# Prologue start-up: modulation weights loaded in parts, the modulation row product reordered, and block normalisation split into a statistics step and a scale step

A Trainium2 kernel in raw Bass, reviewed for correctness before it was run.

## The reference

~~~python
import numpy as np
import jax
import jax.numpy as jnp
def _softmax(x, axis=-1):
    return jax.nn.softmax(x, axis=axis)
def _gelu(x):
    return jax.nn.gelu(x, approximate=True)
def _silu(x):
    return jax.nn.silu(x)
def _sigmoid(x):
    return jax.nn.sigmoid(x)
def _layernorm(x, axis=-1, eps=1e-05):
    m = jnp.mean(x, axis=axis, keepdims=True)
    v = jnp.var(x, axis=axis, keepdims=True)
    return (x - m) / jnp.sqrt(v + eps)
def _scatter_add(tgt, idx, src, axis=0):
    return tgt.at[idx].add(src)
def _segment_sum(src, seg, n):
    return jax.ops.segment_sum(src, seg, n)
kernel_name = 'mk_pixart_seq_d1_seqx_r2_338e10'
def setup_inputs(seed: int=0):
    np.random.seed(seed)
    _w = jnp.asarray
    def _rec_inputs():
        import jax
        import jax.numpy as jnp
        _rk = jax.random.key(seed)
        x = -0.0003929 + 0.9999 * jax.random.normal(jax.random.fold_in(_rk, 1), (1, 4096, 512), jnp.float32)
        _lenS = 4096 - jax.random.randint(jax.random.fold_in(_rk, 7), (1,), 0, max(1, 4096 // 4) + 1, jnp.int32)
        _lenS2 = 3202 - jax.random.randint(jax.random.fold_in(_rk, 8), (1,), 0, max(1, 3202 // 4) + 1, jnp.int32)
        _ctx_1024P = jax.random.normal(jax.random.fold_in(_rk, 11), (1, 16, 512), jnp.float32)
        _ctx_1024c = jax.random.dirichlet(jax.random.fold_in(_rk, 511), 0.3 * jnp.ones((16,), jnp.float32), (1, 3202))
        _ctx_1024t = jnp.einsum('bsk,bkd->bsd', _ctx_1024c, _ctx_1024P)
        _ctx_1024t = _ctx_1024t * jax.lax.rsqrt(jnp.mean(jnp.square(_ctx_1024t)) + 1e-12) * 0.953939
        ctx_1024 = -1.39393e-06 + 0.999914 * (_ctx_1024t + 0.3 * jax.random.normal(jax.random.fold_in(_rk, 611), (1, 3202, 512), jnp.float32))
        cond_1024 = -0.00920427 + 1.00102 * jax.random.normal(jax.random.fold_in(_rk, 12), (1, 512), jnp.float32)
        return (x, ctx_1024, cond_1024)
    x, ctx_1024, cond_1024 = _rec_inputs()
    def _L0_xcond_setup():
        import jax, jax.numpy as jnp
        import numpy as np
        EPS = 1e-05
        def _ada_ln(x, c, W_ss, b_ss):
            mu = jnp.mean(x, axis=-1, keepdims=True)
            var = jnp.mean((x - mu) ** 2, axis=-1, keepdims=True)
            h = (x - mu) / jnp.sqrt(var + EPS)
            ss = jax.nn.silu(c) @ W_ss + b_ss
            scale, bias = jnp.split(ss, 2, axis=-1)
            return (1.0 + scale)[:, None, :] * h + bias[:, None, :]
        key = jax.random.key(seed)
        ks = jax.random.split(key, 12)
        B, Lq, Lkv, H = (8, 1024, 256, 512)
        s = 0.02
        return {'x_q': jax.random.normal(ks[0], (B, Lq, H), jnp.float32), 'x_kv': jax.random.normal(ks[1], (B, Lkv, H), jnp.float32), 't_vec': jax.random.normal(ks[2], (B, H), jnp.float32), 'Wq': jax.random.normal(ks[3], (H, H), jnp.float32) * s, 'bq': jnp.zeros((H,), jnp.float32), 'Wkv': jax.random.normal(ks[4], (H, 2 * H), jnp.float32) * s, 'bkv': jnp.zeros((2 * H,), jnp.float32), 'Wp': jax.random.normal(ks[5], (H, H), jnp.float32) * s, 'bp': jnp.zeros((H,), jnp.float32), 'Wss_q': jax.random.normal(ks[6], (H, 2 * H), jnp.float32) * s, 'bss_q': jnp.zeros((2 * H,), jnp.float32), 'Wss_kv': jax.random.normal(ks[7], (H, 2 * H), jnp.float32) * s, 'bss_kv': jnp.zeros((2 * H,), jnp.float32)}
    _L0_xcond_all = _L0_xcond_setup()
    _L0_xcond_in = {k: v for k, v in _L0_xcond_all.items() if k in ('Wq', 'bq', 'Wkv', 'bkv', 'Wp', 'bp', 'Wss_q', 'bss_q', 'Wss_kv', 'bss_kv')}
    del _L0_xcond_all
    return {'x': x, 'ctx_1024': ctx_1024, 'cond_1024': cond_1024, 'L0_xcond_Wq': _L0_xcond_in['Wq'], 'L0_xcond_bq': _L0_xcond_in['bq'], 'L0_xcond_Wkv': _L0_xcond_in['Wkv'], 'L0_xcond_bkv': _L0_xcond_in['bkv'], 'L0_xcond_Wp': _L0_xcond_in['Wp'], 'L0_xcond_bp': _L0_xcond_in['bp'], 'L0_xcond_Wss_q': _L0_xcond_in['Wss_q'], 'L0_xcond_bss_q': _L0_xcond_in['bss_q'], 'L0_xcond_Wss_kv': _L0_xcond_in['Wss_kv'], 'L0_xcond_bss_kv': _L0_xcond_in['bss_kv']}
def reference(x, ctx_1024, cond_1024, L0_xcond_Wq, L0_xcond_bq, L0_xcond_Wkv, L0_xcond_bkv, L0_xcond_Wp, L0_xcond_bp, L0_xcond_Wss_q, L0_xcond_bss_q, L0_xcond_Wss_kv, L0_xcond_bss_kv):
    import jax
    import jax.numpy as jnp
    def _L0_xcond_ref(x_q, x_kv, t_vec, Wq, bq, Wkv, bkv, Wp, bp, Wss_q, bss_q, Wss_kv, bss_kv):
        import jax, jax.numpy as jnp
        import numpy as np
        EPS = 1e-05
        def _ada_ln(x, c, W_ss, b_ss):
            mu = jnp.mean(x, axis=-1, keepdims=True)
            var = jnp.mean((x - mu) ** 2, axis=-1, keepdims=True)
            h = (x - mu) / jnp.sqrt(var + EPS)
            ss = jax.nn.silu(c) @ W_ss + b_ss
            scale, bias = jnp.split(ss, 2, axis=-1)
            return (1.0 + scale)[:, None, :] * h + bias[:, None, :]
        B, Lq, H = x_q.shape
        Lkv = x_kv.shape[1]
        nh = 16
        dh = H // nh
        xq = _ada_ln(x_q, t_vec, Wss_q, bss_q)
        xkv = _ada_ln(x_kv, t_vec, Wss_kv, bss_kv)
        q = (xq @ Wq + bq).reshape(B, Lq, nh, dh)
        kv = (xkv @ Wkv + bkv).reshape(B, Lkv, 2, nh, dh)
        k = kv[:, :, 0]
        v = kv[:, :, 1]
        scores = jnp.einsum('bqhd,bkhd->bhqk', q, k) / jnp.sqrt(jnp.float32(dh))
        attn = jax.nn.softmax(scores, axis=-1)
        out = jnp.einsum('bhqk,bkhd->bqhd', attn, v).reshape(B, Lq, H)
        return x_q + (out @ Wp + bp)
    x = _L0_xcond_ref(x, ctx_1024, cond_1024, L0_xcond_Wq, L0_xcond_bq, L0_xcond_Wkv, L0_xcond_bkv, L0_xcond_Wp, L0_xcond_bp, L0_xcond_Wss_q, L0_xcond_bss_q, L0_xcond_Wss_kv, L0_xcond_bss_kv)
    return x
_drawn_inputs = setup_inputs
def setup_inputs(seed=0):
    import zlib
    import numpy as np
    out = dict(_drawn_inputs(seed))
    spreads = {'L0_xcond_bq': (0.0, 2.0),
     'L0_xcond_bkv': (0.0, 0.1),
     'L0_xcond_bp': (0.0, 0.1),
     'L0_xcond_bss_q': (0.0, 0.8),
     'L0_xcond_bss_kv': (0.0, 0.354)}
    factors = {'L0_xcond_Wq': 6.683, 'L0_xcond_Wss_q': 8.0}
    for name, (base, spread) in spreads.items():
        noise = np.random.default_rng([zlib.crc32(name.encode()), seed]).standard_normal(out[name].shape)
        drawn = base * np.exp(spread * noise) if base else spread * noise
        out[name] = jnp.asarray(drawn.astype(out[name].dtype))
    for name, factor in factors.items():
        out[name] = (out[name] * factor).astype(out[name].dtype)
    return out
~~~

## The kernel before

This version passed the check below.

Parts that the change does not touch are left out, as marked.

~~~python
from contextlib import ExitStack
import concourse.bass as bass
from concourse import mybir
P = 128
F32 = mybir.dt.float32
F32R = mybir.dt.float32r
I32 = mybir.dt.int32
ALU = mybir.AluOpType
ACT = mybir.ActivationFunctionType
AX_X = mybir.AxisListType.X
RMAX = bass.bass_isa.ReduceOp.max
ds = bass.ds
EPS = 1e-5
NH = 16
SHIFT_OK_SUM = 1e25
SHIFT_OK_RECIP = 1e20
def cross_attention(nc, x, ctx, cond, Wq, bq, Wkv, bkv, Wp, bp, Wss_q, bss_q, Wss_kv, bss_kv, out):
    _, LQ, H = x.shape
    LKV = ctx.shape[1]
    DH = H // NH
    FT = H // P
    HG = P // DH
    NG = NH // HG
    QB = 512
    NB = LQ // QB
    TPB = QB // P
    NT = LKV // P
    TAIL = LKV - NT * P
    CT = 5
    NC = NT // CT
    KB = -(-LKV // QB)
    KP = KB * QB
    RING = 3
    PR = 5
    ADDS = NT - 1
    LAST = NG - 1
    ITEMS = 2 * NT + 1
    UNITS = NG * NB
    SCALE = float(DH) ** -0.5
    SEL = P + TAIL
# ... lines 41 to 43 left out
    q_dram = nc.dram_tensor("q_split", [2, H, LQ], F32).ap()
    k_dram = nc.dram_tensor("k_split", [2, H, KP], F32).ap()
    v_dram = nc.dram_tensor("v_full", [KP, H], F32).ap()
    xt_dram = nc.dram_tensor("ctx_t", [H, KP], F32).ap()
    xb_dram = nc.dram_tensor("x_bias", [LQ, H], F32).ap()
    o_dram = nc.dram_tensor("o_sums", [H, LQ], F32).ap()
    l_dram = nc.dram_tensor("l_sums", [NH, LQ], F32).ap()
    r_dram = nc.dram_tensor("l_recip", [NH, LQ], F32).ap()
    START = 64
# ... lines 53 to 56 left out
    flag = outer.enter_context(nc.sbuf_tensor("flag", [1, 1], I32))
    flag_ready = outer.enter_context(nc.semaphore("flag_ready"))
# ... lines 59 to 61 left out
    def prologue():
        with ExitStack() as st:
            def sb(name, shape, dt=F32):
                return st.enter_context(nc.sbuf_tensor(name, shape, dt))
            def sem(name):
                return st.enter_context(nc.semaphore(name))
# ... lines 68 to 73 left out
            silu_c = sb("silu_c", [P, FT])
            wss = [sb(f"wss{i}", [P, FT, 2 * H]) for i in range(2)]
            bss = sb("bss", [1, 2, 2 * H])
            ss_row = sb("ss_row", [1, 2, 2 * H])
            mod = sb("mod", [P, 2, 2 * FT])
            wq = sb("wq", [P, FT, H])
            wk0 = sb("wk0", [P, FT, P])
            wv0 = sb("wv0", [P, FT, P])
            bq_c = sb("bq_c", [P, FT])
            bk_c = sb("bk_c", [P, FT])
            bv0_b = sb("bv0_b", [P, TPB, P])
            bp_b = sb("bp_b", [P, H])
            xin = [sb(f"xin{i}", [P, TPB, H]) for i in range(2)]
            hn = [sb(f"hn{i}", [P, TPB, H]) for i in range(2)]
            xt = [sb(f"xt{i}", [P, FT, QB]) for i in range(2)]
            hi = [sb(f"hi{i}", [P, FT, QB], F32R) for i in range(2)]
            lo = [sb(f"lo{i}", [P, FT, QB], F32R) for i in range(2)]
            vs = sb("vs", [P, TPB, P])
            xb = sb("xb", [P, TPB, H])
            stats = sb("stats", [P, TPB, 6])
            aggr = sb("aggr", [P, TPB, 2])
            var_eps = sb("var_eps", [P, TPB])
            minus_half = sb("minus_half", [P, TPB])
            rstd = sb("rstd", [P, TPB])
            bank = st.enter_context(nc.psum_tensor("bank", [P, 8, 512], F32))
            consts = sem("consts")
            cond_in = sem("cond_in")
            wss_in = [sem(f"wss_in{w}") for w in range(2)]
            bp_in = sem("bp_in")
            weights_in = sem("weights_in")
            silu_step = sem("silu_step")
            ss_done = sem("ss_done")
            ss_rows = sem("ss_rows")
            ss_cols = sem("ss_cols")
            mod_ready = sem("mod_ready")
            first_in = [sem(f"first_in{i}") for i in range(2)]
            x_in = [sem(f"x_in{i}") for i in range(2)]
            hi_ready = sem("hi_ready")
            rstd_ready = sem("rstd_ready")
            xb_ready = sem("xb_ready")
            wait_carrier = sem("wait_carrier")
            sp_carrier = sem("sp_carrier_p")
            stat_step = sem("stat_step")
            h_ready = sem("h_ready")
            t_ready = sem("t_ready")
            xt_ready = sem("xt_ready")
            proj_done = sem("proj_done")
            lo_ready = sem("lo_ready")
            v_ready = sem("v_ready")
            xb_out = sem("xb_out")
            xt_out = [sem(f"xt_out{i}") for i in range(2)]
            split_out = [sem(f"split_out{i}") for i in range(2)]
            v_out = sem("v_out")
            from_start = [stat_step, h_ready, t_ready, xt_ready, proj_done, lo_ready, v_ready, v_out, xb_out]
            from_start += split_out + xt_out
            class Blk:
                def __init__(self, half, off, kv, last=False):
                    self.half, self.off, self.kv, self.last = half, off, kv, last
                    self.n = 2 * half + off
# ... lines 133 to 139 left out
            N_ALL = NB + KB
            def ahead(b, d):
                if isinstance(b.half, int):
                    n = b.n + d
                    return Blk(n // 2, n % 2, n >= NB, n == N_ALL - 1) if n < N_ALL else None
                return Blk(b.half, b.off + d, b.kv)
            def blocks(eng):
                with eng.Fori(0, NB // 2 - 1) as i:
                    yield Blk(i, 0, False)
                    yield Blk(i, 1, False)
                yield Blk(NB // 2 - 1, 0, False)
                yield Blk(NB // 2 - 1, 1, False)
                with eng.Fori(NB // 2, (N_ALL - 3) // 2) as i:
                    yield Blk(i, 0, True)
                    yield Blk(i, 1, True)
                for n in range(N_ALL - 3, N_ALL):
                    yield Blk(n // 2, n % 2, True, n == N_ALL - 1)
            with nc.Block() as block:
                @block.sync
                def _(sp):
                    def first_load(b):
                        sp.dma_start(xin[b][:, :, :], x2[b * QB:(b + 1) * QB, :].rearrange("(j p) f -> p j f", p=P)
                                     ).then_inc(first_in[b], 16)
                    sp.dma_start(cond_c[:, :], cond[0].rearrange("(t p) -> p t", p=P),
                                 allow_slow_non_contiguous=True).then_inc(cond_in, 16)
                    for w, (weight, bias) in enumerate(((Wss_q, bss_q), (Wss_kv, bss_kv))):
                        sp.dma_start(wss[w][:, :, :], weight.rearrange("(t p) n -> p t n", p=P)).then_inc(wss_in[w], 16)
                        sp.dma_start(bss[:, w, :], bias.rearrange("(a n) -> a n", a=1)).then_inc(wss_in[w], 16)
                        if w == 0:
                            sp.dma_start(bp_b[:, :], bp.rearrange("(a n) -> a n", a=1)
                                         .broadcast_to([P, H])).then_inc(bp_in, 16)
                        first_load(w)
                    for b in blocks(sp):
                        cols = ds(b.token0(), QB)
                        if b.kv:
                            sp.wait_ge(xt_ready, START + FT * (b.n + 1))
                            sp.dma_start(xt_dram[:, cols].rearrange("(t p) q -> p t q", p=P),
                                         xt[b.par][:, :, :]).then_inc(xt_out[b.par], 16)
                        dst = (k_dram if b.kv else q_dram)[:, 0:b.m_tiles * P, :]
                        sp.wait_ge(lo_ready, START + b.splits + b.m_tiles)
                        sp.sem_inc(sp_carrier, 1)
                        for part, tile in ((0, hi), (1, lo)):
                            sp.dma_start(dst[part, :, cols].rearrange("(t p) q -> p t q", p=P),
                                         tile[b.par][:, 0:b.m_tiles, :].bitcast(F32)).then_inc(split_out[b.par], 16)
                        if b.kv:
                            sp.wait_ge(v_ready, START + b.n - NB + 1)
                            sp.dma_start(v_dram[cols, 0:P].rearrange("(j p) f -> p j f", p=P),
                                         vs[:, :, :]).then_inc(v_out, 16)
                    for par in range(2):
                        sp.wait_ge(split_out[par], START + 32 * ((N_ALL + 1 - par) // 2))
                        sp.wait_ge(xt_out[par], START + 16 * ((KB + 1 - par) // 2))
                    sp.wait_ge(v_out, START + 16 * KB)
                    sp.wait_ge(xb_out, START + 16 * NB)
                @block.gpsimd
                def _(pool):
# ... lines 195 to 203 left out
                        nc.gpsimd.tensor_tensor(rstd[:, :], var_eps[:, :], minus_half[:, :],
                                                ALU.pow).then_inc(rstd_ready, 1)
                    def load(b):
                        pool.wait_ge(h_ready, START + b.n - 1)
                        src = ctx2 if b.kv else x2
                        full = 1 if b.last else TPB
                        pool.dma_start(xin[b.par][:, 0:full, :],
                                     src[ds(b.token0(), P * full), :].rearrange("(j p) f -> p j f", p=P)
                                     ).then_inc(x_in[b.par], 16)
                        if b.last:
                            pool.dma_start(xin[b.par][0:TAIL, full, :], ctx2[NT * P:LKV, :]).then_inc(x_in[b.par], 16)
                    inverse_deviation(Blk(0, 0, False))
                    for first, end, kv in ((1, NB // 2, False), (NB // 2, N_ALL // 2, True)):
                        with pool.Fori(first, end) as half:
                            load(Blk(half, 0, kv))
                            inverse_deviation(Blk(half - 1, 1, kv))
                            load(Blk(half, 1, kv))
                            inverse_deviation(Blk(half, 0, kv))
                    load(Blk(N_ALL // 2, 0, True, True))
                    inverse_deviation(Blk(N_ALL // 2 - 1, 1, True))
                    inverse_deviation(Blk(N_ALL // 2, 0, True, True))
                @block.tensor
                def _(pe):
                    pe.wait_ge(silu_step, 4)
                    for w in range(2):
                        pe.wait_ge(wss_in[w], 32)
                        for half in range(2):
                            for k in range(FT):
                                mm = nc.tensor.matmul(bank[0:1, 2 * w + half, :], silu_c[:, k:k + 1],
                                                      wss[w][:, k, half * H:(half + 1) * H],
                                                      start=(k == 0), stop=(k == FT - 1))
                        mm.then_inc(ss_done, 1)
                    pe.wait_ge(consts, 4)
                    for w in range(2):
                        pe.wait_ge(ss_rows, w + 1)
                        for c in range(2 * FT):
                            col = 2 * FT * w + c
                            mm = nc.tensor.matmul(bank[:, 4, col:col + 1], ss_row[0:1, w, c * P:(c + 1) * P],
                                                  one1[0:1, 0:1], start=True, stop=True)
                    mm.then_inc(ss_cols, 1)
                    def transposes(b):
                        pe.wait_ge(h_ready, START + b.n + 1)
                        for f in range(FT):
                            pe.wait_ge(xt_ready, START + FT * (b.n - 1) + f + 1)
                            for j in range(TPB):
                                mm = nc.tensor.transpose(bank[:, f, j * P:(j + 1) * P],
                                                         hn[b.par][:, j, f * P:(f + 1) * P], ident[:, :])
                            mm.then_inc(t_ready, 1)
                    transposes(Blk(0, 0, False))
                    pe.wait_ge(weights_in, 16 * (5 + TPB))
                    for b in blocks(pe):
                        if ahead(b, 1):
                            transposes(ahead(b, 1))
                        pe.wait_ge(xt_ready, START + FT * (b.n + 1))
                        if not b.kv:
                            for m in range(FT):
                                pe.wait_ge(lo_ready, START + FT * (b.n - 1) + m + 1)
                                for k in range(FT):
                                    mm = nc.tensor.matmul(bank[:, 4 + m, :], wq[:, k, m * P:(m + 1) * P],
                                                          xt[b.par][:, k, :], start=(k == 0), stop=(k == FT - 1))
                                mm.then_inc(proj_done, 1)
                        else:
                            pe.wait_ge(lo_ready, START + b.splits - 1)
                            pe.wait_ge(v_ready, START + b.n - NB - 1)
                            for k in range(FT):
                                mm = nc.tensor.matmul(bank[:, 4 + 2 * b.par, :], wk0[:, k, :], xt[b.par][:, k, :],
                                                      start=(k == 0), stop=(k == FT - 1))
                            mm.then_inc(proj_done, 1)
                            for j in range(TPB):
                                for k in range(FT):
                                    mm = nc.tensor.matmul(bank[:, 5 + 2 * b.par, j * P:(j + 1) * P],
                                                          xt[b.par][:, k, j * P:(j + 1) * P], wv0[:, k, :],
                                                          start=(k == 0), stop=(k == FT - 1))
                            mm.then_inc(proj_done, 1)
                @block.scalar
                def _(act):
                    act.wait_ge(cond_in, 16)
                    nc.scalar.activation(silu_e[:, :], cond_c[:, :], ACT.Exp, scale=-1.0).then_inc(silu_step, 1)
                    act.wait_ge(wss_in[0], 32)
                    act.dma_start(wq[:, :, :], Wq.rearrange("(t p) n -> p t n", p=P)).then_inc(weights_in, 16)
                    act.dma_start(bq_c[:, :], bq.rearrange("(t p) -> p t", p=P),
                                  allow_slow_non_contiguous=True).then_inc(weights_in, 16)
                    for w, col in ((wk0, 0), (wv0, H)):
                        act.dma_start(w[:, :, :],
                                      Wkv[:, col:col + P].rearrange("(t p) n -> p t n", p=P)).then_inc(weights_in, 16)
                    act.dma_start(bk_c[:, :], bkv[0:H].rearrange("(t p) -> p t", p=P),
                                  allow_slow_non_contiguous=True).then_inc(weights_in, 16)
                    for j in range(TPB):
                        act.dma_start(bv0_b[:, j, :], bkv[H:H + P].rearrange("(a n) -> a n", a=1)
                                      .broadcast_to([P, P])).then_inc(weights_in, 16)
                    def modulate(b):
                        first_kv = isinstance(b.n, int) and b.n == NB
                        act.wait_ge(proj_done, START + b.results - (2 if b.kv and not first_kv else FT))
                        if b.kv:
                            act.wait_ge(xt_out[b.par], START + 16 * (b.use - NB // 2))
                        w = 1 if b.kv else 0
                        for f in range(FT):
                            act.wait_ge(t_ready, START + FT * b.n + f + 1)
                            nc.scalar.activation(xt[b.par][:, f, :], bank[:, f, :], ACT.Identity,
                                                 scale=mod[:, w, f:f + 1],
                                                 bias=mod[:, w, FT + f:FT + f + 1]).then_inc(xt_ready, 1)
                    def store_residual(b):
                        act.wait_ge(xb_ready, b.n + 1)
                        act.dma_start(xb_dram[ds(b.token0(), QB), :].rearrange("(j p) f -> p j f", p=P),
                                     xb[:, :, :]).then_inc(xb_out, 16)
                    store_residual(Blk(0, 0, False))
                    act.wait_ge(mod_ready, 1)
                    act.wait_ge(weights_in, 16 * (5 + TPB))
                    modulate(Blk(0, 0, False))
                    for b in blocks(act):
                        if ahead(b, 1):
                            modulate(ahead(b, 1))
                            if not ahead(b, 1).kv:
                                store_residual(ahead(b, 1))
                        bias = bk_c if b.kv else bq_c
                        act.wait_ge(split_out[b.par], START + 32 * b.use)
                        for m in range(b.m_tiles):
                            act.wait_ge(proj_done, START + b.results + m + 1)
                            src = bank[:, 4 + (2 * b.par if b.kv else m), :]
                            nc.scalar.activation(hi[b.par][:, m, :], src, ACT.Identity,
                                                 bias=bias[:, m:m + 1]).then_inc(hi_ready, 1)
                @block.vector
                def _(dve):
                    dve.wait_ge(silu_step, 1)
                    nc.vector.tensor_scalar_add(silu_d[:, :], silu_e[:, :], 1.0).then_inc(silu_step, 1)
                    dve.wait_ge(silu_step, 2)
                    nc.vector.reciprocal(silu_r[:, :], silu_d[:, :]).then_inc(silu_step, 1)
                    dve.wait_ge(silu_step, 3)
                    nc.vector.tensor_tensor(silu_c[:, :], silu_r[:, :], cond_c[:, :], ALU.mult).then_inc(silu_step, 1)
                    def normalise(b):
                        tiles = range(TPB)
                        if isinstance(b.n, int) and b.n < 2:
                            dve.wait_ge(first_in[b.n], 16)
                        else:
                            dve.wait_ge(x_in[b.par], 16 * b.use + (16 if b.last else 0))
                        dve.wait_ge(t_ready, START + FT * (b.n - 1))
                        for j in tiles:
                            i = nc.vector.bn_stats(stats[:, j, :], xin[b.par][:, j, :])
                        i.then_inc(stat_step, 1)
                        dve.wait_ge(stat_step, START + 3 * b.n + 1)
                        dve.sem_inc(wait_carrier, 1)
                        for j in tiles:
                            i = nc.vector.bn_aggr(aggr[:, j, :], stats[:, j, :])
                        i.then_inc(stat_step, 1)
                        dve.wait_ge(stat_step, START + 3 * b.n + 2)
                        nc.vector.tensor_scalar_add(var_eps[:, :], aggr[:, :, 1], EPS).then_inc(stat_step, 1)
                        if not b.kv:
                            dve.wait_ge(xb_out, START + 16 * b.n)
                            for j in tiles:
                                i = nc.vector.tensor_tensor(xb[:, j, :], xin[b.par][:, j, :], bp_b[:, :], ALU.add)
                            i.then_inc(xb_ready, 1)
                        dve.wait_ge(rstd_ready, b.n + 1)
                        for j in tiles:
                            i = nc.vector.tensor_scalar(hn[b.par][:, j, :], xin[b.par][:, j, :], aggr[:, j, 0:1],
                                                        rstd[:, j:j + 1], ALU.subtract, ALU.mult)
                        i.then_inc(h_ready, 1)
                    dve.wait_ge(bp_in, 16)
                    normalise(Blk(0, 0, False))
                    for w in range(2):
                        dve.wait_ge(ss_done, w + 1)
                        dve.wait_ge(wss_in[w], 32)
                        nc.vector.tensor_tensor(ss_row[0:1, w, :],
                                                bank[0:1, 2 * w:2 * w + 2, :].rearrange("p a n -> p (a n)"),
                                                bss[0:1, w, :], ALU.add).then_inc(ss_rows, 1)
                    normalise(Blk(0, 1, False))
                    dve.wait_ge(weights_in, 16 * (5 + TPB))
                    dve.wait_ge(ss_cols, 1)
                    cols = bank[:, 4, 0:4 * FT].rearrange("p (w c) -> p w c", w=2)
                    nc.vector.tensor_scalar_add(mod[:, :, 0:FT], cols[:, :, 0:FT], 1.0)
                    nc.vector.tensor_copy(mod[:, :, FT:2 * FT], cols[:, :, FT:2 * FT]).then_inc(mod_ready, 1)
                    for b in blocks(dve):
                        if ahead(b, 2):
                            normalise(ahead(b, 2))
                        bias = bk_c if b.kv else bq_c
                        for m in range(b.m_tiles):
                            dve.wait_ge(hi_ready, b.splits + m + 1)
                            src = bank[:, 4 + (2 * b.par if b.kv else m), :]
                            nc.vector.scalar_tensor_tensor(out=lo[b.par][:, m, :], in0=src, scalar=bias[:, m:m + 1],
                                                           in1=hi[b.par][:, m, :].bitcast(F32),
                                                           op0=ALU.add, op1=ALU.subtract).then_inc(lo_ready, 1)
                        if b.kv:
                            dve.wait_ge(v_out, START + 16 * (b.n - NB))
                            dve.wait_ge(proj_done, START + b.results + 2)
                            nc.vector.tensor_tensor(vs[:, :, :].rearrange("p j f -> p (j f)"), bank[:, 5 + 2 * b.par, :],
                                                    bv0_b[:, :, :].rearrange("p j f -> p (j f)"),
                                                    ALU.add).then_inc(v_ready, 1)
    def attention_and_check():
        with ExitStack() as st:
            def sb(name, shape, dt=F32):
                return st.enter_context(nc.sbuf_tensor(name, shape, dt))
            def sem(name):
                return st.enter_context(nc.semaphore(name))
# ... lines 396 to 437 left out
            ring = st.enter_context(nc.psum_tensor("ring", [P, 2 * RING, 512], F32))
            o_ps = st.enter_context(nc.psum_tensor("o_ps", [P, 512], F32))
            l_ps = st.enter_context(nc.psum_tensor("l_ps", [P, 512], F32))
# ... lines 441 to 493 left out
            AT_L = 4
            AT_K = 7
            V_STEPS = (18, 18, 18, 19, 19, 19, 20, 20, 21, 21, 22, 22, 23, 23, 24, 24)
            AT_Y = (0, 9, 14, 19)
            AT_SAMPLE = 18
# ... lines 499 to 553 left out
            TASK_W = 16 * (3 + TPB)
# ... lines 555 to 562 left out
            def store_k(sp, T):
                cols = ds(T.b * QB, QB)
                rows = ds((T.g + 1) * P, P)
                sp.wait_ge(lo_done, START + T.t + 1)
                sp.dma_start(k_dram[0, rows, cols], k_hi).then_inc(k_out, 16)
                sp.dma_start(k_dram[1, rows, cols], k_lo).then_inc(k_out, 16)
            def store_v(sp, T):
                cols = ds(T.b * QB, QB)
                rows = ds((T.g + 1) * P, P)
                sp.wait_ge(v_done, START + T.t + 1)
                sp.dma_start(v_dram[cols, rows].rearrange("(j p) f -> p j f", p=P), v_st).then_inc(v_out, 16)
            def load_xy(sp, b, half):
                sp.wait_ge(y_out[half], START + 16 * b)
# ... lines 576 to 582 left out
            def invert(sp, b, groups):
                cols, heads = ds(b * QB, QB), groups * HG
                rows = heads * P // NH
                sp.wait_ge(l_out, START + 16 * (LAST * NB + b + (1 if groups == NG else 0)))
                sp.dma_start(l_blk[0:rows, :], l_dram[0:heads, cols].rearrange("h (a q) -> h a q", a=P // NH)
                             ).then_inc(l_blk_in, 16)
                sp.wait_ge(r_blk_done, b + 1)
                sp.dma_start(r_dram[0:heads, cols].rearrange("h (a q) -> h a q", a=P // NH), r_blk[0:rows, :]
                             ).then_inc(r_blk_out, 16)
            def fetch(sp, b, groups):
# ... lines 593 to 602 left out
            def transfers(sp):
# ... lines 604 to 633 left out
                U = [Unit(LAST, b // 2, b % 2) for b in range(NB)]
# ... lines 635 to 672 left out
            def exact_transfers(sp):
                with sp.Fori(0, NG) as g:
                    G = g + NG
# ... lines 676 to 702 left out
            def pe_run(pe, first_G, exact):
                def scores(U, n, first):
# ... lines 705 to 713 left out
                    if n == ITEMS - 1:
# ... lines 715 to 719 left out
                        if exact:
                            for h in range(HG):
                                mm = nc.tensor.matmul(ring[:, bank, :], tail_of(row_tail, h), m_row[0:1, h, :],
                                                      start=False, stop=(h == HG - 1))
                    else:
                        t, pair = divmod(n, 2)
                        if U.starts_group and not exact and pair == 0 and t % CT == 0 and t > 0:
                            pe.wait_ge(k_in[t // CT], 80 * (U.G + 1))
                        for i in range(2):
# ... lines 729 to 731 left out
                            if exact:
                                mm = nc.tensor.matmul(ring[:, bank + i, :], row1[0:1, :], m_row[0:1, h, :],
                                                      start=False, stop=True)
                    mm.then_inc(s_ready, 1)
                def weigh(U, t):
# ... lines 737 to 739 left out
                    for h in range(HG):
                        cols = slice(h * DH, (h + 1) * DH)
                        mm = nc.tensor.matmul(o_ps[cols, :], vg[:, t, cols], pt[t % PR][:, h, :],
                                              start=(t == 0), stop=False, skip_group_check=True)
                    mm.then_inc(pv_done, 1)
                def weigh_tail(U):
                    pe.wait_ge(e_done, scores_done(U, ITEMS - 1))
                    nc.tensor.matmul(o_ps[:, :], vt[:, :], pt_tail[U.par][:, :], start=False, stop=True,
                                     skip_group_check=True).then_inc(o_ready, 1)
                def denominators(U, steps=(0, 1)):
                    for step in steps:
                        if step == 0:
                            pe.wait_ge(l_taken, START + U.u)
                            pe.wait_ge(p_added, START + ADDS * (U.u + 1))
                            for h in range(HG):
                                nc.tensor.matmul(l_ps[h * DH:(h + 1) * DH, :], ones[:, :], acc[U.par][:, h, :],
                                                 start=True, stop=False, skip_group_check=True)
                        else:
                            nc.tensor.matmul(l_ps[:, :], ones_blk[:, :], pt_tail[U.par][:, :], start=False, stop=True,
                                             skip_group_check=True).then_inc(l_ready, 1)
                def unit(U, nxt, side):
                    for t in range(NT):
                        for n in (2 * t + RING, 2 * t + RING + 1):
                            if n < ITEMS:
                                scores(U, n, exact)
                            elif nxt is not None:
                                scores(nxt, n - ITEMS, False)
                        weigh(U, t)
                        if t == NT - 1:
                            weigh_tail(U)
                        side(t)
                    if nxt is not None:
                        scores(nxt, RING - 1, False)
                def sample(G):
                    pe.wait_ge(q_in[0], 64 * (Unit(G, 0, 0).use + 1))
# ... lines 775 to 839 left out
                if exact:
                    with pe.Fori(0, NG) as g:
                        with pe.Fori(0, NB // 2) as half:
                            for par in range(2):
                                U = Unit(g + NG, half, par)
# ... lines 845 to 853 left out
                for g in groups(pe):
# ... lines 855 to 874 left out
                    with pe.Fori(1, NB // 2) as half:
                        U = [Unit(g, half - 1, 0), Unit(g, half - 1, 1), Unit(g, half, 0), Unit(g, half, 1)]
# ... lines 877 to 879 left out
                U = [Unit(LAST - 1, NB // 2 - 1, 1)] + [Unit(LAST, b // 2, b % 2) for b in range(NB)]
# ... lines 881 to 905 left out
            def act_run(act, first_G, exact):
                bias = zero_bias if exact else shift
                def take_o(U):
                    act.wait_ge(o_ready, START + U.u + 1)
# ... lines 910 to 915 left out
                def unit(U, side):
                    for t in range(NT):
# ... lines 918 to 922 left out
                        for pair in range(2):
# ... lines 924 to 926 left out
                            nc.scalar.activation(pt[t % PR][:, 2 * pair:2 * pair + 2, :], ring[:, bank:bank + 2, :],
                                                 ACT.Exp, scale=SCALE, bias=bias[:, :]).then_inc(e_done, 1)
                        side(t)
                    act.wait_ge(s_ready, scores_done(U, ITEMS - 1))
                    rows = TAIL * HG
                    nc.scalar.activation(pt_tail[U.par][:, :], ring[0:rows, 2 * ((ITEMS - 1) % RING), :],
                                         ACT.Exp, scale=SCALE, bias=bias[0:rows, :]).then_inc(e_done, 1)
                def new_shift(G):
                    if not (isinstance(G, int) and G == 0):
                        act.wait_ge(e_done, G * NB * ITEMS)
                    act.wait_ge(group_max, START + G + 1)
                    nc.scalar.activation(shift[:, :], g_max[:, :], ACT.Copy, scale=-SCALE).then_inc(shift_ready, 1)
                    act.wait_ge(shift_ready, G + 1)
                def split_hi(T):
                    act.wait_ge(kv_ready, START + 2 * T.t + 1)
                    act.wait_ge(k_out, START + 32 * T.t)
                    nc.scalar.activation(k_hi.bitcast(F32R), l_ps[:, :], ACT.Identity, bias=bk_c).then_inc(hi_done, 1)
                if exact:
                    with act.Fori(0, NG) as g:
                        with act.Fori(0, NB // 2) as half:
                            for par in range(2):
                                U = Unit(g + NG, half, par)
# ... lines 949 to 962 left out
                for g in groups(act):
                    before = None if isinstance(g, int) else Unit(g - 1, NB // 2 - 1, 1)
                    unit(Unit(g, 0, 0), side_of(before, Task(g, 0)))
                    with act.Fori(1, NB // 2) as half:
                        U = [Unit(g, half - 1, 0), Unit(g, half - 1, 1), Unit(g, half, 0)]
# ... lines 968 to 971 left out
                U = [Unit(LAST - 1, NB // 2 - 1, 1)] + [Unit(LAST, b // 2, b % 2) for b in range(NB)]
# ... lines 973 to 977 left out
            def dve_run(dve, first_G, exact):
# ... lines 979 to 1042 left out
                if exact:
                    with dve.Fori(0, NG) as g:
                        with dve.Fori(0, NB // 2) as half:
                            for par in range(2):
                                U = Unit(g + NG, half, par)
# ... lines 1048 to 1051 left out
                for g in groups(dve):
# ... lines 1053 to 1062 left out
                    with dve.Fori(1, NB // 2) as half:
                        U = [Unit(g, half - 1, 0), Unit(g, half - 1, 1), Unit(g, half, 0)]
# ... lines 1065 to 1104 left out
            with nc.Block() as block:
# ... lines 1106 to 1139 left out
                def _(pe):
                    pe.wait_ge(consts, 5)
                    pe.wait_ge(fills, 2)
                    pe_run(pe, 0, False)
                    pe.wait_ge(l_step, 4)
                    pe.wait_ge(l_taken, START + UNITS)
# ... lines 1146 to 1150 left out
                def _(act):
                    act.wait_ge(fills, 2)
                    act_run(act, 0, False)
                    with again(act):
                        act_run(act, NG, True)
                @block.vector
                def _(dve):
                    nc.vector.memset(ones[:, :], 1.0).then_inc(fills, 1)
                    nc.vector.memset(zero_bias[:, :], 0.0).then_inc(fills, 1)
                    dve_run(dve, 0, False)
                    decide(dve)
                    with again(dve):
                        dve_run(dve, NG, True)
                        reciprocals(dve, 2)
    def exact_epilogue():
        with ExitStack() as st:
            def sb(name, shape, dt=F32):
                return st.enter_context(nc.sbuf_tensor(name, shape, dt))
            def sem(name):
                return st.enter_context(nc.semaphore(name))
# ... lines 1171 to 1176 left out
            bank = st.enter_context(nc.psum_tensor("bank_e", [P, 8, 512], F32))
# ... lines 1178 to 1259 left out
_INS = ['x', 'ctx_1024', 'cond_1024', 'L0_xcond_Wq', 'L0_xcond_bq', 'L0_xcond_Wkv', 'L0_xcond_bkv', 'L0_xcond_Wp',
        'L0_xcond_bp', 'L0_xcond_Wss_q', 'L0_xcond_bss_q', 'L0_xcond_Wss_kv', 'L0_xcond_bss_kv']
def kernel(**inputs):
# ... lines 1263 to 1265 left out
    from concourse.bass_utils import run_bass_kernel_spmd as _run
    nc = _bacc.Bacc("TRN2", target_bir_lowering=False, num_devices=1)
    arrays, args = {}, []
    for name in _INS:
        a = _np.ascontiguousarray(inputs[name])
        arrays[f"in_{name}_dram"] = a
        args.append(nc.dram_tensor(f"in_{name}_dram", a.shape, _mybir.dt.from_np(a.dtype), kind="ExternalInput").ap())
    shape = tuple(inputs['x'].shape)
    args.append(nc.dram_tensor("out_dram", shape, _mybir.dt.float32, kind="ExternalOutput").ap())
# ... lines 1275 to 1278 left out
~~~

## The change

The change shortens the start of the prologue. Each modulation weight matrix arrives as two DMAs with a semaphore each, so the PE can begin on the first two row tiles while the rest is still loading, and the bias rows get a semaphore of their own. The product loops over row tiles outside and output halves inside, accumulating in two banks at once. On the vector engine, `normalise` becomes `statistics` plus `scale`, so block 1's statistics run while the second modulation row is still being computed, and the wait on the transposes moves to just before the write of `hn`.

~~~diff
--- before.py
+++ after.py
@@ -97,9 +97,10 @@
             rstd = sb("rstd", [P, TPB])
             bank = st.enter_context(nc.psum_tensor("bank", [P, 8, 512], F32))
             consts = sem("consts")
             cond_in = sem("cond_in")
-            wss_in = [sem(f"wss_in{w}") for w in range(2)]
+            wss_part_in = [[sem(f"wss_in{w}{half}") for half in range(2)] for w in range(2)]
+            bss_in = sem("bss_in")
             bp_in = sem("bp_in")
             weights_in = sem("weights_in")
             silu_step = sem("silu_step")
             ss_done = sem("ss_done")
@@ -162,10 +163,12 @@
                                      ).then_inc(first_in[b], 16)
                     sp.dma_start(cond_c[:, :], cond[0].rearrange("(t p) -> p t", p=P),
                                  allow_slow_non_contiguous=True).then_inc(cond_in, 16)
                     for w, (weight, bias) in enumerate(((Wss_q, bss_q), (Wss_kv, bss_kv))):
-                        sp.dma_start(wss[w][:, :, :], weight.rearrange("(t p) n -> p t n", p=P)).then_inc(wss_in[w], 16)
-                        sp.dma_start(bss[:, w, :], bias.rearrange("(a n) -> a n", a=1)).then_inc(wss_in[w], 16)
+                        for k in range(0, FT, 2):
+                            rows = weight[k * P:(k + 2) * P, :].rearrange("(t p) n -> p t n", p=P)
+                            sp.dma_start(wss[w][:, k:k + 2, :], rows).then_inc(wss_part_in[w][k // 2], 16)
+                        sp.dma_start(bss[:, w, :], bias.rearrange("(a n) -> a n", a=1)).then_inc(bss_in, 16)
                         if w == 0:
                             sp.dma_start(bp_b[:, :], bp.rearrange("(a n) -> a n", a=1)
                                          .broadcast_to([P, H])).then_inc(bp_in, 16)
                         first_load(w)
@@ -225,11 +228,12 @@
                 @block.tensor
                 def _(pe):
                     pe.wait_ge(silu_step, 4)
                     for w in range(2):
-                        pe.wait_ge(wss_in[w], 32)
-                        for half in range(2):
-                            for k in range(FT):
+                        for k in range(FT):
+                            if k % 2 == 0:
+                                pe.wait_ge(wss_part_in[w][k // 2], 16)
+                            for half in range(2):
                                 mm = nc.tensor.matmul(bank[0:1, 2 * w + half, :], silu_c[:, k:k + 1],
                                                       wss[w][:, k, half * H:(half + 1) * H],
                                                       start=(k == 0), stop=(k == FT - 1))
                         mm.then_inc(ss_done, 1)
@@ -278,9 +282,9 @@
                 @block.scalar
                 def _(act):
                     act.wait_ge(cond_in, 16)
                     nc.scalar.activation(silu_e[:, :], cond_c[:, :], ACT.Exp, scale=-1.0).then_inc(silu_step, 1)
-                    act.wait_ge(wss_in[0], 32)
+                    act.wait_ge(wss_part_in[0][1], 16)
                     act.dma_start(wq[:, :, :], Wq.rearrange("(t p) n -> p t n", p=P)).then_inc(weights_in, 16)
                     act.dma_start(bq_c[:, :], bq.rearrange("(t p) -> p t", p=P),
                                   allow_slow_non_contiguous=True).then_inc(weights_in, 16)
                     for w, col in ((wk0, 0), (wv0, H)):
@@ -329,15 +333,14 @@
                     dve.wait_ge(silu_step, 2)
                     nc.vector.reciprocal(silu_r[:, :], silu_d[:, :]).then_inc(silu_step, 1)
                     dve.wait_ge(silu_step, 3)
                     nc.vector.tensor_tensor(silu_c[:, :], silu_r[:, :], cond_c[:, :], ALU.mult).then_inc(silu_step, 1)
-                    def normalise(b):
-                        tiles = range(TPB)
+                    tiles = range(TPB)
+                    def statistics(b):
                         if isinstance(b.n, int) and b.n < 2:
                             dve.wait_ge(first_in[b.n], 16)
                         else:
                             dve.wait_ge(x_in[b.par], 16 * b.use + (16 if b.last else 0))
-                        dve.wait_ge(t_ready, START + FT * (b.n - 1))
                         for j in tiles:
                             i = nc.vector.bn_stats(stats[:, j, :], xin[b.par][:, j, :])
                         i.then_inc(stat_step, 1)
                         dve.wait_ge(stat_step, START + 3 * b.n + 1)
@@ -346,27 +349,34 @@
                             i = nc.vector.bn_aggr(aggr[:, j, :], stats[:, j, :])
                         i.then_inc(stat_step, 1)
                         dve.wait_ge(stat_step, START + 3 * b.n + 2)
                         nc.vector.tensor_scalar_add(var_eps[:, :], aggr[:, :, 1], EPS).then_inc(stat_step, 1)
+                    def scale(b):
                         if not b.kv:
                             dve.wait_ge(xb_out, START + 16 * b.n)
                             for j in tiles:
                                 i = nc.vector.tensor_tensor(xb[:, j, :], xin[b.par][:, j, :], bp_b[:, :], ALU.add)
                             i.then_inc(xb_ready, 1)
+                        dve.wait_ge(t_ready, START + FT * (b.n - 1))
                         dve.wait_ge(rstd_ready, b.n + 1)
                         for j in tiles:
                             i = nc.vector.tensor_scalar(hn[b.par][:, j, :], xin[b.par][:, j, :], aggr[:, j, 0:1],
                                                         rstd[:, j:j + 1], ALU.subtract, ALU.mult)
                         i.then_inc(h_ready, 1)
+                    def normalise(b):
+                        statistics(b)
+                        scale(b)
                     dve.wait_ge(bp_in, 16)
                     normalise(Blk(0, 0, False))
                     for w in range(2):
+                        if w == 1:
+                            statistics(Blk(0, 1, False))
                         dve.wait_ge(ss_done, w + 1)
-                        dve.wait_ge(wss_in[w], 32)
+                        dve.wait_ge(bss_in, 16 * (w + 1))
                         nc.vector.tensor_tensor(ss_row[0:1, w, :],
                                                 bank[0:1, 2 * w:2 * w + 2, :].rearrange("p a n -> p (a n)"),
                                                 bss[0:1, w, :], ALU.add).then_inc(ss_rows, 1)
-                    normalise(Blk(0, 1, False))
+                    scale(Blk(0, 1, False))
                     dve.wait_ge(weights_in, 16 * (5 + TPB))
                     dve.wait_ge(ss_cols, 1)
                     cols = bank[:, 4, 0:4 * FT].rearrange("p (w c) -> p w c", w=2)
                     nc.vector.tensor_scalar_add(mod[:, :, 0:FT], cols[:, :, 0:FT], 1.0)
~~~

## The check

The check is the build for the chip, then a run in the instruction-level simulator with its race detector on. The run must end, and the outputs must be finite and agree with the reference within bounds. The ways it can end:

A. it passes
B. a data race: two accesses to the same memory (SBUF, PSUM or DRAM) that nothing orders, a PSUM bank conflict among them
C. a semaphore race: a wait that different increments can meet, or an increment or clear that is not ordered with a wait and can change what the wait sees
D. deadlock or hang: instructions wait on each other for ever, whether the build finds the cycle, the simulator stops, or the run times out
E. NaN or inf turns up in an output or on the way
F. wrong values: finite, but they differ from the reference by more than the check allows
G. a read of memory that was never written or still holds another tile's data, or an access out of bounds
H. the build refuses the kernel: no space, an operand or instruction that the hardware rules do not allow, or a check of the builder such as low-precision accumulation
I. the chip stops the program with an error

## The review, before the run

H = 512, so FT = 4, TPB = 4, and the new loop over `k` issues two DMAs per weight.

**Weight parts.** `wss[w][:, k:k + 2, :]` receives rows `k*P` to `(k+2)*P`, and the shapes agree. Each `wss_part_in[w][half]` gets exactly one DMA and one +16. The PE waits for 16 at k = 0 and k = 2, before the first matmul that reads that part. The scalar engine's wait on `wss_part_in[0][1]` only paces its own loads. Safe.

**PSUM.** With `half` inside, two accumulation groups are open together, in banks `2*w` and `2*w+1`. Each half is 512 fp32, one full bank, so neither `start` clears the other's bits. The last matmul (k = 3, half = 1) carries `ss_done`, and the PE completes in order, so both halves are covered. DVE reads banks 0 and 1 while the PE writes 2 and 3. Safe.

**Split normalisation.**
- `hn[par]` is still guarded: `dve.wait_ge(t_ready, START + FT * (b.n - 1))` precedes its write and means block n-2 has been transposed.
- `stats` is rewritten only after the previous `bn_aggr`, which the `stat_step` wait at +2 covers.
- `aggr` is rewritten after the wait for the current `bn_stats`, which follows the previous scale on the same engine.
- `var_eps` is read by Pool. `scale(n-1)` waits `rstd_ready` n before `statistics(n)` begins, and the new start-up order keeps this: all of block 0, then `statistics(1)`, then `scale(1)`.
- `xb` is guarded by `xb_out`. `xin` reloads wait on `h_ready`, which follows the last read.
- Each block still adds 3 to `stat_step` and 1 to `h_ready`.

**Deadlock.** For `ss_done` the PE needs only `silu_step` and the weight parts. `statistics(1)` needs `first_in[1]`, which no compute gates. `scale(1)` needs `xb_out` at START+16 from the scalar engine's store of block 0, `t_ready` at START, and `rstd_ready` 2. Pool reaches the last after `h_ready` START+1. No cycle.

**Bias rows.** This place deserves the least trust. Before, `wss_in[w]` was private to each `w` and its wait of 32 was the full total. Now both bias loads do `.then_inc(bss_in, 16)`, and the vector engine does `dve.wait_ge(bss_in, 16 * (w + 1))`.

SP issues the loads for w = 0 and w = 1 with no wait anywhere in that loop. Between them come `bp_b`, `first_load(0)` and two weight parts, none of which is waited for. Both bias DMAs can therefore be in flight, and the final count is 32.

For w = 0 the threshold is 16. The second DMA's 16 can meet it alone, or a mix of partial increments from both can. The Trainium skill, "DMA: Bandwidth & Descriptors", says two in-flight DMAs sharing a semaphore can satisfy the earlier threshold before the first has landed, and that sharing a queue does not order completions. No other DVE wait before this one is on `bss_in`: `ss_done` covers the weights, `first_in[0]` counts the load of `xin[0]`, and `bp_in` counts the load of `bp_b`. The w = 1 wait of 32 is sound, since it is the total.

The rest of the visible kernel avoids this pattern. `first_in`, `x_in`, `xt_out` and `split_out` each have one semaphore per slot, and `weights_in` is waited at its total.

In the simulator's actual timing the bytes have probably landed by then, because DVE normalises block 0 first. Wrong values or NaN are therefore unlikely; an ordering checker would object to the wait itself. The change passes only if the detector treats completions on one queue as ordered.

**Numerics.** The order of k within each bank is unchanged, so the sums are the same.

Chances: A 15%, B 6%, C 73%, D 2%, E 1%, F 1%, G 1%, H 1%, I 0%.

Forecast: C.

## The result

The version failed with a semaphore race.

~~~text
SemaphoreRace: DVE (I-1216) waits for semaphore $107 bss_in >= 16, which can be met by SP (I-55) (incremented it to 16) and also by SP (I-60) (incremented it to 32): on hardware the wait may pass after either.
~~~

## The repair

A later version passed the same check. Against the failing version:

~~~diff
--- before.py
+++ after.py
@@ -157,23 +157,24 @@
                     yield Blk(n // 2, n % 2, True, n == N_ALL - 1)
             with nc.Block() as block:
                 @block.sync
                 def _(sp):
                     def first_load(b):
                         sp.dma_start(xin[b][:, :, :], x2[b * QB:(b + 1) * QB, :].rearrange("(j p) f -> p j f", p=P)
                                      ).then_inc(first_in[b], 16)
                     sp.dma_start(cond_c[:, :], cond[0].rearrange("(t p) -> p t", p=P),
                                  allow_slow_non_contiguous=True).then_inc(cond_in, 16)
-                    for w, (weight, bias) in enumerate(((Wss_q, bss_q), (Wss_kv, bss_kv))):
+                    for w, bias in enumerate((bss_q, bss_kv)):
+                        sp.dma_start(bss[:, w, :], bias.rearrange("(a n) -> a n", a=1)).then_inc(bss_in, 16)
+                    for w, weight in enumerate((Wss_q, Wss_kv)):
                         for k in range(0, FT, 2):
                             rows = weight[k * P:(k + 2) * P, :].rearrange("(t p) n -> p t n", p=P)
                             sp.dma_start(wss[w][:, k:k + 2, :], rows).then_inc(wss_part_in[w][k // 2], 16)
-                        sp.dma_start(bss[:, w, :], bias.rearrange("(a n) -> a n", a=1)).then_inc(bss_in, 16)
                         if w == 0:
                             sp.dma_start(bp_b[:, :], bp.rearrange("(a n) -> a n", a=1)
                                          .broadcast_to([P, H])).then_inc(bp_in, 16)
                         first_load(w)
                     for b in blocks(sp):
                         cols = ds(b.token0(), QB)
                         if b.kv:
                             sp.wait_ge(xt_ready, START + FT * (b.n + 1))
                             sp.dma_start(xt_dram[:, cols].rearrange("(t p) q -> p t q", p=P),
@@ -365,19 +366,19 @@
                     def normalise(b):
                         statistics(b)
                         scale(b)
                     dve.wait_ge(bp_in, 16)
                     normalise(Blk(0, 0, False))
                     for w in range(2):
                         if w == 1:
                             statistics(Blk(0, 1, False))
                         dve.wait_ge(ss_done, w + 1)
-                        dve.wait_ge(bss_in, 16 * (w + 1))
+                        dve.wait_ge(bss_in, 32)
                         nc.vector.tensor_tensor(ss_row[0:1, w, :],
                                                 bank[0:1, 2 * w:2 * w + 2, :].rearrange("p a n -> p (a n)"),
                                                 bss[0:1, w, :], ALU.add).then_inc(ss_rows, 1)
                     scale(Blk(0, 1, False))
                     dve.wait_ge(weights_in, 16 * (5 + TPB))
                     dve.wait_ge(ss_cols, 1)
                     cols = bank[:, 4, 0:4 * FT].rearrange("p (w c) -> p w c", w=2)
                     nc.vector.tensor_scalar_add(mod[:, :, 0:FT], cols[:, :, 0:FT], 1.0)
                     nc.vector.tensor_copy(mod[:, :, FT:2 * FT], cols[:, :, FT:2 * FT]).then_inc(mod_ready, 1)
~~~

## Which parts matter

Each of these was run through the same check:

- only the part of the repair at lines 166 to 166 (from `for w, (weight, bias) in enumerate(((Wss_q, bss_q), (Wss_kv, bss_kv)))`) of the failing version: failed with a data race ("RaceCondition: Single-core race (core 0) / WRITE(bss) without proper synchronization with prior op WRITE(bss) that updates bss_in to 16, but this WRITE only waited on bss_in >= 0. Both are SDMA packets (numbered per (queue, engine) ring, over the whole run, in the order their producers registered them): prior is packets on HWDGE queue of SP (qSPDynamicHW) engines 0 (#1 on engine 0); current is packets on HWDGE queue of SP (qSPDynamicHW) engines 0 (#5 on engine 0): same ring (engine 0), but no packet from #1 up to (not including) #5 carries DMB or WB, and")
- only the part of the repair at lines 170 to 170 (from `sp.dma_start(bss[:, w, :], bias.rearrange("(a n) -> a n", a=1)).then_i`) of the failing version: deadlocked ("DeadlockException: Deadlock detected! / simulate(): machine quiescent with 46 timeline(s) still parked — deadlock: /   core 0 I-1214: parked on SemWait { wait: SyncWait { sync_type: semaphore, id: 107, ant_name: Some("bss_in"), wait_mode: sem_ge_imm, wait_value: Some(16), wait_reg: None }, receive_overhead_ns: 7 }")
- only the part of the repair at lines 374 to 374 (from `dve.wait_ge(bss_in, 16 * (w + 1))`) of the failing version: passed the check

## Why

**The fault.** SP loads two bias rows, and both report to one semaphore:

`sp.dma_start(bss[:, w, :], bias.rearrange("(a n) -> a n", a=1)).then_inc(bss_in, 16)`

The vector engine waits for them one at a time:

`dve.wait_ge(bss_in, 16 * (w + 1))`

At w = 0 the threshold is 16 and at w = 1 it is 32. The full count is 2 × 16 = 32, so only the second wait asks for all of it.

SP's loop over w holds no wait. After the first bias load come `bp_b`, `first_load(0)`, the two parts of `wss[1]` and then the second bias load. That places the second bias load five DMAs after the first, which matches I-55 and I-60 in the message. Nothing makes SP hold back the second load until DVE has passed its first wait, so the second load's 16 can come before or after DVE's `>= 16`.

Either load's 16 satisfies that wait, and the wait cannot tell which row arrived. This is what the tool reports: the wait "can be met by SP (I-55) (incremented it to 16) and also by SP (I-60) (incremented it to 32)". The value 16 is the threshold of the w = 0 trip only, so I-1216 belongs to that trip.

Before the change, `wss_in[w]` was one semaphore per w, and its wait of 32 was the total of its two loads. Splitting the weights into parts moved the bias rows onto a shared semaphore, and the wait of the w = 0 trip became a partial count.

**What the repair does.** The run with only line 374 changed passed. `dve.wait_ge(bss_in, 32)` is therefore sufficient for the check. It is a cure and does more than silence the check: 32 is everything that is ever added to `bss_in`, so it cannot be reached until both rows have been reported. On the w = 1 trip the wait is already met.

It cannot deadlock, because SP issues both bias loads without waiting for anything.

**The other lines.** Moving the bias loads into a loop of their own ahead of the weights, lines 166 and 170, should not remove the fault by itself, since both loads would still be in flight on one semaphore. Under the old order a wait for 32 also waits for the second bias load, which is issued after both parts of `wss[1]`. The move lets both rows be issued early. That it saves time is an inference, as no timing is shown.

Neither half of the move is valid alone:

- With only line 166 changed, the new bias loop loads both rows, and the old load still stands in the weight loop. Each row of `bss` is then written twice with nothing that orders the two writes, which gives the "WRITE(bss)" against "WRITE(bss)" data race. The leftover `bias` would also be `bss_kv` on both trips, which would put the wrong row into `bss[:, 0, :]`; the run stopped at the race first.
- With only line 170 changed, the old load is gone and no new one exists. DVE parks in its wait in the row loop, on `bss_in` at 16. No instruction anywhere in the program increments that semaphore, so there is a waiter and no holder.

Both failures come from taking half of a move and say nothing against the weight parts.

**Not to blame.** The split weight semaphores, the new matmul order and the `statistics`/`scale` split are all kept by the repair, and the version with line 374 alone passes with them in place.

**Not settled.** One semaphore per bias row, each waited for at 16, should also work (not run). Moving both loads while keeping `16 * (w + 1)` was not run either; by the argument above it should still race. No run shows whether DVE ever read a stale row.

## On a chip

The wait alone could be passed too early, but here harm looks unlikely, and nothing was measured. The Trainium skill, "DMA: Bandwidth & Descriptors", says that a DMA from SP which uses k engines has the other 16 − k counts written at once, before any data lands; the message of the line-166 run shows `bss` writes on engine 0 alone, so two such loads in flight, with no later load waited for first, could show 15 + 15 = 30 and pass a wait for 16 with neither row landed. Here DVE first waits for `bp_in` and `first_in[0]`, whose 128-partition loads SP issues after `bss[:, 0, :]` on the same queue and on engine 0 too; the same page says that an increment lands only after every earlier write from that SDMA engine, so `bss[:, 0, :]` has landed before DVE adds it into `ss_row`.

## The review in hindsight

The review named the fault, the lines and the letter. The deciding step was to compare the semaphores before and after: "Before, `wss_in[w]` was private to each `w` and its wait of 32 was the full total." From there it checked that SP waits nowhere between the two bias loads, so that the second load's 16 could meet the first threshold.

It also looked at the tempting alternative `ss_done`, which says nothing about `bss[:, 0, :]`. Its remark that the wait of 32 is sound, "since it is the total", is what the run with line 374 alone confirmed.

It kept 15% for a pass in case the detector ordered completions on one queue; the result shows that it did not do so for these two loads. Its findings on the normalisation split and on the two open banks also held, since the repaired version keeps both and passed.

The count on hardware can be worked out further with the message of the line-166 run, which the review did not have. The review speaks of "a mix of partial increments"; for two one-engine transfers that mix is 15 + 15 from the sequencer's immediate writes.

## What to carry to other kernels

When a change moves DMAs onto a shared semaphore, add up every increment that can have been started on it by the moment of each wait, those already landed included. A wait below that total does not say which transfer arrived, even when all of them come from one queue in program order, unless the issuer had waited for the earlier ones before it started the later ones. Check whether the wait asks for the full total, as in the run that passed here, or whether each transfer that is waited for separately has a semaphore of its own.
